# A change to a kernel

A Trainium2 kernel in Tile for eight cores. Each change is traced through the code before it is run; then its result is given, and at the end why.

## The inputs

From the reference program:

~~~python
kernel_name = 'mk_recurrent_d1_jaxref_r2_92911a'
~~~

The reference program's inputs, by name, type and shape, before any split over the cores:

~~~text
L0_attn_x: bfloat16 [4, 1024, 1024]
L0_attn_Wq: bfloat16 [1024, 1024]
L0_attn_Wk: bfloat16 [256, 1024]
L0_attn_Wv: bfloat16 [256, 1024]
L0_attn_Wo: bfloat16 [1024, 1024]
L0_ffn_in_gamma: bfloat16 [1024]
L0_ffn_in_beta: bfloat16 [1024]
L0_ffn_agg_w: bfloat16 [1024, 1024]
L0_ffn_agg_b: bfloat16 [1024]
L0_ffn_pn_gamma: bfloat16 [1024]
L0_ffn_pn_beta: bfloat16 [1024]
L0_ffn_d1_w: bfloat16 [1024, 4096]
L0_ffn_d1_b: bfloat16 [4096]
L0_ffn_d2_w: bfloat16 [4096, 1024]
L0_ffn_d2_b: bfloat16 [1024]
L0_ffn_bc_w: bfloat16 [1024, 1024]
L0_ffn_bc_b: bfloat16 [1024]
L0_ffn_gate_w: bfloat16 [1024, 1024]
L0_ffn_gate_b: bfloat16 [1024]
L0_ffn_out_gamma: bfloat16 [1024]
L0_ffn_out_beta: bfloat16 [1024]
~~~

## The kernel

This version passes the check below.

~~~python
import numpy as np
import concourse.bass as bass
import concourse.tile as tile
from concourse import bass_isa, mybir
from concourse.masks import make_identity
from concourse.libnrt import (
    PhysicalAddress,
    get_dma_mask_from_physical,
    logical_to_physical_core_id,
)
F32 = mybir.dt.float32
BF16 = mybir.dt.bfloat16
AF = mybir.ActivationFunctionType
OP = mybir.AluOpType
AX = mybir.AxisListType
RED = bass_isa.ReduceOp
ENG = mybir.EngineType
ALL8 = ("core_a", "core_b", "hbm")
GROUPS = [list(range(8))]
def input_shard_spec():
    return {
        "L0_attn_x": (("core_a", "core_b"), None, None),
        "L0_attn_Wq": ("hbm", None),
        "L0_attn_Wk": ("hbm", None),
        "L0_attn_Wv": ("hbm", None),
        "L0_attn_Wo": ("hbm", None),
        "L0_ffn_agg_w": (None, "hbm"),
        "L0_ffn_agg_b": ("hbm",),
        "L0_ffn_d1_w": (None, ALL8),
        "L0_ffn_d1_b": (ALL8,),
        "L0_ffn_d2_w": (ALL8, None),
        "L0_ffn_bc_w": (None, "hbm"),
        "L0_ffn_bc_b": ("hbm",),
        "L0_ffn_gate_w": (None, "hbm"),
        "L0_ffn_gate_b": ("hbm",),
        "L0_ffn_out_gamma": ("hbm",),
        "L0_ffn_out_beta": ("hbm",),
    }
def route(arm, rank):
    lg = arm.logical
    dst = logical_to_physical_core_id(lg - lg % 8 + rank, arm.node_id_4, trn_type="TRN2")
    pa = PhysicalAddress.from_phys(dst)
    return pa, get_dma_mask_from_physical(arm.pa.phys, dst)
def bits(mask):
    return bin(mask).count("1")
def pick(mask, n):
    out, got = 0, 0
    for e in range(16):
        if mask >> e & 1 and got < n:
            out |= 1 << e
            got += 1
    return out
def kernel(tc, ins, outs):
    nc = tc.nc
    out = outs[0]
    i = {k.replace("L0_attn_", "").replace("L0_ffn_", ""): v for k, v in ins.items()}
    i = {k: v[:] for k, v in i.items()}
    x = i["x"]
    x = x.rearrange("b t c -> (b t) c")
    V, S, G, T, SP = nc.vector, nc.scalar, nc.gpsimd, nc.tensor, nc.sync
    eye = nc.inline_tensor(
        np.repeat(np.repeat(np.eye(4, dtype=np.float32), 2, axis=0)[:, None, :], 128, axis=1), name="eye4"
    )
    gat = nc.dram_tensor("gat", [4, 1024, 1024], BF16)
    from contextlib import ExitStack
    with ExitStack() as es:
        pool = lambda name, bufs=1: es.enter_context(tc.sbuf_pool(name=name, bufs=bufs))
        const, work = pool("const"), pool("work", 2)
        pp = es.enter_context(tc.psum_pool(name="ps", bufs=1))
        CH = [(0, 1), (2, 3), (4, 5), (6,), (7,)]
        NC = len(CH)
        chunk = {t: c for c, ts in enumerate(CH) for t in ts}
        r_agg = const.tile([4, 8, 128], BF16, name="r_agg")
        r_d2 = [const.tile([32, 8, 128], BF16, name=f"r_d2_{k}") for k in range(4)]
        yo = [const.tile([128, 4, 128 * len(CH[c])], BF16, name=f"yo{c}") for c in range(NC)]
        r_st = [const.tile([128, 4, 2], F32, name=f"r_st{c}") for c in range(2)]
        cc = es.enter_context(
            tc.collective(
                replica_groups=GROUPS,
                shared_outs=[r_agg[:]] + [r[:] for r in r_d2] + [t[:] for t in yo] + [t[:] for t in r_st] + [gat[:]],
                sems=17 + NC,
            )
        )
        s_agg, s_d2, s_st = cc.sems[0], cc.sems[1:5], cc.sems[5:7]
        s_y, s_out = cc.sems[9 : 9 + NC], cc.sems[9 + NC : 17 + NC]
        sent_y, sent_out = cc.sems[7], cc.sems[8]
        pid = SP.partition_id()
        h = pid & 1
        xt = const.tile([128, 8, 1024], BF16, name="xt", tag="xt")
        xv = x.rearrange("(t p) c -> p t c", p=128)
        wq_n = const.tile([128, 4, 1024], BF16, name="wq_n", tag="natA")
        wk_n = const.tile([128, 1024], BF16, name="wk_n")
        wv_n = const.tile([128, 1024], BF16, name="wv_n")
        wo_n = const.tile([128, 4, 2, 512], BF16, name="wo_n")
        gw = const.tile([128, 8, 512], BF16, name="gw")
        aw = const.tile([128, 8, 512], BF16, name="aw", tag="natB")
        d1 = const.tile([128, 8, 512], BF16, name="d1", tag="d1")
        d2 = const.tile([128, 4, 1024], BF16, name="d2", tag="d2")
        bw = const.tile([128, 8, 512], BF16, name="bw")
        xh = const.tile([128, 8, 512], BF16, name="xh")
        kp = lambda w: w.rearrange("(k p) o -> p k o", p=128)
        gam = const.tile([128, 512], BF16, name="gam")
        bet = const.tile([128, 512], BF16, name="bet")
        rowv = lambda a: a.rearrange("(o f) -> o f", o=1)
        held = []
        def ld(o, in_):
            d = SP.dma_start(out=o, in_=in_)
            if held:
                tc.add_manual_dep(d.ins, held[0].ins.name, mybir.DependencyInfo(mybir.DependencyClass.Sync, mybir.DependencyReason.DATA), reason="keep the DMA queues short for the send")
            return d
        def load(o, in_, n):
            step = 8 // n
            for k in range(0, 8, step):
                ld(o[:, k : k + step], in_[:, k : k + step])
        def ld_x(t):
            ld(xt[:, t, :], xv[:, t, :])
        xr8 = const.tile([8, 128], BF16, name="xr8")
        ld(xr8[:], x[1023, :].rearrange("(k p) -> k p", p=128))
        load(aw[:], kp(i["agg_w"]), 4)
        ld_x(0)
        ld_x(1)
        ld(wk_n[:], i["Wk"])
        ld_x(2)
        ld_x(3)
        ld(wv_n[:], i["Wv"])
        wqv = i["Wq"].rearrange("(o p) c -> p o c", p=128)
        for o in range(4):
            ld(wq_n[:, o, :], wqv[:, o, :])
        def loads2():
            load(d1[:], kp(i["d1_w"]), 4)
            for o in range(4):
                ld(d2[:, o, :], kp(i["d2_w"])[:, o, :])
            for t in range(4, 8):
                ld_x(t)
        def loads3():
            load(gw[:], kp(i["gate_w"]), 4)
            load(bw[:], kp(i["bc_w"]), 4)
            ld(gb[:], rowv(i["gate_b"]))
            ld(bcb[:], rowv(i["bc_b"]))
            for t in range(0, 8, 2):
                ld(xh[:, t : t + 2, :], xv[:, t : t + 2, bass.ds(h * 512, 512)])
            ld(gam[:], rowv(i["out_gamma"]).broadcast_to([128, 512]))
            ld(bet[:], rowv(i["out_beta"]).broadcast_to([128, 512]))
            wov = i["Wo"].rearrange("(o p) c -> p o c", p=128)
            for o in range(0, 4, 2):
                ld(wo_n[:, o : o + 2, 0, :], wov[:, o : o + 2, bass.ds(h * 512, 512)])
                ld(wo_n[:, o : o + 2, 1, :], wov[:, o : o + 2, bass.ds(512 - h * 512, 512)])
        sel = const.tile([128, 4], F32, name="sel")
        SP.dma_start(out=sel[:], in_=eye[bass.ds(pid, 1), :, :].rearrange("o p f -> (o p) f"))
        prm = const.tile([48, 128], BF16, name="prm")
        row = 0
        at = {}
        for nm in ["in_gamma", "in_beta", "agg_b", "pn_gamma", "pn_beta", "d1_b", "d2_b"]:
            n = i[nm].shape[0] // 128
            S.dma_start(out=prm[row : row + n, :], in_=i[nm].rearrange("(k p) -> k p", p=128))
            at[nm] = (row, n)
            row += n
        gb = const.tile([1, 512], BF16, name="gb")
        bcb = const.tile([1, 512], BF16, name="bcb")
        rowv = lambda a: a.rearrange("(o f) -> o f", o=1)
        nh = const.tile([128, 8], F32, name="nh")
        V.memset(nh[:], -0.5)
        ident = const.tile([128, 128], BF16, name="ident")
        make_identity(nc, ident[:])
        inv_n = const.tile([128, 128], F32, name="inv_n")
        V.memset(inv_n[:], 1.0 / 1024)
        ones_b = const.tile([1, 128], BF16, name="ones_b")
        V.memset(ones_b[:], 1.0)
        m_band0 = const.tile([128, 128], BF16, name="m_band0")
        V.memset(m_band0[:], 1.0)
        G.affine_select(out=m_band0[:], in_=m_band0[:], pattern=[[-1, 128]], compare_op=OP.is_gt, fill=0.0, base=0, channel_multiplier=1)
        G.memset(m_band0[0:4, :], 1.0)
        def ps_s(shape, dt, name):
            return pp.tile(shape, dt, tag="S", bufs=2, name=name)
        def ps_acc(shape, dt, name):
            return pp.tile(shape, dt, tag="acc", bufs=2, name=name)
        def ps_mm(shape, dt, name):
            return pp.tile(shape, dt, tag="mm", bufs=1, name=name)
        alt = {"on": True, "k": 0}
        def ps_b(shape, dt, name):
            alt["k"] ^= 1
            if alt["k"] and (alt["on"] or not chain):
                return (ps_ch if not chain else ps_acc)(shape, dt, name)
            return ps_mm(shape, dt, name)
        def ps_ch(shape, dt, name):
            return pp.tile(shape, dt, tag="ch", bufs=1, name=name)
        prmT = const.tile([128, 48], F32, name="prmT")
        def params():
            ptp = ps_s([128, 48], BF16, "ptp")
            T.transpose(ptp[:], prm[:, :], ident[0:48, 0:48])
            V.tensor_copy(out=prmT[:], in_=ptp[:])
        P = lambda nm: prmT[:, at[nm][0] : at[nm][0] + at[nm][1]]
        perblk = lambda a, n: a.rearrange("p (k o) -> p k o", o=1).broadcast_to([128, a.shape[1], n])
        xnT = const.tile([128, 8, 1024], BF16, name="xnT")
        mr = const.tile([128, 8, 2], F32, name="mr")
        flip = [0]
        first_ops = []
        def evac(o, in_):
            flip[0] ^= 1
            if flip[0]:
                V.tensor_copy(out=o, in_=in_)
            else:
                S.copy(out=o, in_=in_)
        def ln_tile(t):
            st = work.tile([128, 2, 6], F32, name="st")
            for k in range(2):
                bn = V.bn_stats(out=st[:, k, :], in_=xt[:, t, k * 512 : k * 512 + 512])
                tc.add_manual_dep(bn.ins, first_ops[0].ins.name, mybir.DependencyInfo(mybir.DependencyClass.NoSync, mybir.DependencyReason.DATA), reason="the chain's start goes first")
            V.bn_aggr(out=mr[:, t, :], in_=st[:])
            V.tensor_scalar(out=mr[:, t, 1:2], in0=mr[:, t, 1:2], scalar1=1e-5, scalar2=None, op0=OP.add)
            G.tensor_tensor(out=mr[:, t, 1:2], in0=mr[:, t, 1:2], in1=nh[:, 0:1], op=OP.pow)
            xn_t = work.tile([128, 1024], BF16, name="xn_t")
            V.tensor_scalar(out=xn_t[:], in0=xt[:, t, :], scalar1=mr[:, t, 0:1], scalar2=mr[:, t, 1:2], op0=OP.subtract, op1=OP.mult)
            ps = ps_s([128, 8, 128], BF16, "tps")
            for k in range(8):
                T.transpose(ps[:, k, :], xn_t[:, k * 128 : k * 128 + 128], ident[:])
            S.copy(out=xnT[:, :, t * 128 : t * 128 + 128], in_=ps[:])
        def w_tr(src, dst):
            ps = ps_s([128, 8, 128], BF16, "tps")
            for k in range(8):
                T.transpose(ps[:, k, :], src(k), ident[:])
            evac(dst, ps[:])
        wkT = const.tile([128, 8, 128], BF16, name="wkT")
        wvT = const.tile([128, 8, 128], BF16, name="wvT")
        wqT = const.tile([128, 8, 4, 2, 64], BF16, name="wqT")
        woT = const.tile([128, 2, 4, 512], BF16, name="woT")
        th2 = const.tile([128, 2, 8, 4], F32, name="th2")
        th = th2[:, 0]
        def chain_ln(t2, n, dst, eps, twice=False):
            V.tensor_tensor(out=t2[:, 1], in0=t2[:, 0], in1=t2[:, 0], op=OP.mult)
            ps = ps_ch([128, 16 * n], F32, "cps")
            T.matmul(ps[:], lhsT=inv_n[:], rhs=t2.rearrange("p a k b -> p (a k b)"), start=True, stop=True)
            sm = work.tile([128, 2, n], F32, name=f"sm_{n}")
            V.tensor_reduce(out=sm[:], in_=ps[:].rearrange("p (a k b) -> p a b k", a=2, k=8), axis=AX.X, op=OP.add)
            m2 = work.tile([128, n], F32, name=f"m2_{n}")
            V.tensor_tensor(out=m2[:], in0=sm[:, 0], in1=sm[:, 0], op=OP.mult)
            if twice:
                V.tensor_tensor(out=m2[:], in0=sm[:, 1], in1=m2[:], op=OP.subtract)
                V.tensor_scalar(out=m2[:], in0=m2[:], scalar1=1.0 + eps[1], scalar2=eps[0] * eps[1], op0=OP.mult, op1=OP.add)
            else:
                V.scalar_tensor_tensor(out=m2[:], in0=sm[:, 1], scalar=eps, in1=m2[:], op0=OP.add, op1=OP.subtract)
            G.tensor_tensor(out=m2[:], in0=m2[:], in1=nh[:, 0:n], op=OP.pow)
            V.tensor_tensor(out=dst, in0=t2[:, 0], in1=sm[:, 0].rearrange("p (o b) -> p o b", o=1).broadcast_to([128, 8, n]), op=OP.subtract)
            return m2
        chain = []
        def stage(gap, cost):
            return lambda f: chain.append((gap, cost, f))
        def stats_mm(t2, n):
            V.tensor_tensor(out=t2[:, 1], in0=t2[:, 0], in1=t2[:, 0], op=OP.mult)
            ps = ps_ch([128, 16 * n], F32, "cps")
            T.matmul(ps[:], lhsT=inv_n[:], rhs=t2.rearrange("p a k b -> p (a k b)"), start=True, stop=True)
            sm = work.tile([128, 2, n], F32, name=f"sm_{n}")
            V.tensor_reduce(out=sm[:], in_=ps[:].rearrange("p (a k b) -> p a b k", a=2, k=8), axis=AX.X, op=OP.add)
            m2 = work.tile([128, n], F32, name=f"m2_{n}")
            V.tensor_tensor(out=m2[:], in0=sm[:, 0], in1=sm[:, 0], op=OP.mult)
            return sm, m2
        bcol = lambda a, k: a.rearrange("p (o b) -> p o b", o=1).broadcast_to([128, k, a.shape[1]])
        xl2 = const.tile([128, 2, 8, 1], F32, name="xl2")
        xz = const.tile([128, 8, 1], F32, name="xz")
        xln = const.tile([128, 8, 1], BF16, name="xln")
        identf = const.tile([128, 128], F32, name="identf")
        G.tensor_copy(out=identf[:], in_=ident[:])
        @stage(0.0, 0.1)
        def _():
            xps = ps_ch([128, 8], BF16, "xps")
            T.transpose(xps[:], xr8[:], ident[0:8, 0:8])
            V.tensor_copy(out=xl2[:, 0, :, 0], in_=xps[:])
        @stage(0.6, 0.2)
        def _():
            sm, m2 = stats_mm(xl2[:], 1)
            V.tensor_tensor(out=m2[:], in0=sm[:, 1], in1=m2[:], op=OP.subtract)
            V.tensor_scalar(out=m2[:], in0=m2[:], scalar1=1.0 + 1e-6, scalar2=1e-11, op0=OP.mult, op1=OP.add)
            G.tensor_tensor(out=m2[:], in0=m2[:], in1=nh[:, 0:1], op=OP.pow)
            V.tensor_tensor(out=xz[:], in0=xl2[:, 0], in1=bcol(sm[:, 0], 8), op=OP.subtract)
            params()
            V.scalar_tensor_tensor(out=xz[:], in0=xz[:], scalar=m2[:, 0:1], in1=perblk(P("in_gamma"), 1), op0=OP.mult, op1=OP.mult)
            first_ops.append(V.tensor_tensor(out=xln[:], in0=xz[:], in1=perblk(P("in_beta"), 1), op=OP.add))
        asb = const.tile([128, 4], F32, name="asb")
        @stage(1.6, 0.8)
        def _():
            aps = ps_ch([128, 4], F32, "aps")
            for m in range(4):
                for k in range(8):
                    T.matmul(aps[:, m : m + 1], lhsT=aw[:, k, m * 128 : m * 128 + 128], rhs=xln[:, k, :], start=k == 0, stop=k == 7)
            V.tensor_tensor(out=asb[:], in0=aps[:], in1=P("agg_b"), op=OP.add)
        atb = const.tile([4, 128], BF16, name="atb")
        @stage(0.4, 0.3)
        def _():
            ats = ps_ch([4, 128], F32, "ats")
            T.transpose(ats[:], asb[:], identf[:])
            V.tensor_copy(out=atb[:], in_=ats[:])
            inc = cc.remote_dma_broadcast_einops(r_agg[:], atb[:], remote_sem=s_agg, repeat="R p f -> S p R f")
            held[:] = [cc.last_trigger]
            loads2()
            held[:] = []
            cc.wait_inc(s_agg, inc, acquire=[r_agg[:]])
        pnb = const.tile([128, 8], BF16, name="pnb")
        d1b = const.tile([128, 4], F32, name="d1b")
        @stage(4.5, 0.3)
        def _():
            tps = ps_ch([128, 8, 4], F32, "thp")
            for r in range(8):
                T.matmul(tps[:, r, :], lhsT=r_agg[:, r, :], rhs=ident[0:4, 0:4], start=True, stop=True)
            V.tensor_copy(
                out=th.rearrange("p (h m) b -> p h m b", h=2),
                in_=tps[:].rearrange("p (b h) m -> p h m b", h=2),
            )
        def chain_step(step):
            tz = work.tile([128, 8, 4], F32, name="tzc")
            tT = work.tile([128, 8, 4], BF16, name="tT")
            rstd = []
            @stage(1.2, 0.25)
            def _():
                sm, m2 = stats_mm(th2[:], 4)
                V.tensor_tensor(out=tz[:], in0=th, in1=bcol(sm[:, 0], 8), op=OP.subtract)
                V.tensor_tensor(out=tT[:], in0=tz[:], in1=perblk(P("pn_gamma"), 4), op=OP.mult)
                V.scalar_tensor_tensor(out=m2[:], in0=sm[:, 1], scalar=1e-6, in1=m2[:], op0=OP.add, op1=OP.subtract)
                G.tensor_tensor(out=m2[:], in0=m2[:], in1=nh[:, 0:4], op=OP.pow)
                V.tensor_tensor(out=th, in0=th, in1=perblk(P("d2_b"), 4), op=OP.add)
                rstd.append(m2)
            if step == 0:
                @stage(0.3, 0.8)
                def _():
                    V.tensor_copy(out=pnb[:], in_=P("pn_beta"))
                    fps = ps_s([128, 4], F32, "fps")
                    for m in range(4):
                        for k in range(8):
                            T.matmul(fps[:, m : m + 1], lhsT=d1[:, k, m * 128 : m * 128 + 128], rhs=pnb[:, k : k + 1], start=k == 0, stop=k == 7)
                    V.tensor_tensor(out=d1b[:], in0=fps[:], in1=P("d1_b"), op=OP.add)
            hg = work.tile([128, 4, 4], BF16, name="hg")
            @stage(1.6, 0.8)
            def _():
                hps = ps_ch([128, 4, 4], F32, "hps")
                for m in range(4):
                    for k in range(8):
                        T.matmul(hps[:, m, :], lhsT=d1[:, k, m * 128 : m * 128 + 128], rhs=tT[:, k, :], start=k == 0, stop=k == 7)
                hs = work.tile([128, 4, 4], F32, name="hs")
                V.tensor_tensor(out=hs[:], in0=hps[:], in1=bcol(rstd[0][:], 4), op=OP.mult)
                V.tensor_tensor(out=hs[:], in0=hs[:], in1=perblk(d1b[:], 4), op=OP.add)
                S.activation(out=hg[:], in_=hs[:], func=AF.Gelu)
            ob = work.tile([32, 128], BF16, name="ob")
            o32 = work.tile([128, 32], BF16, name="o32")
            @stage(2.5, 0.8)
            def _():
                ops = ps_ch([128, 8, 4], F32, "ops")
                for n in range(8):
                    for m in range(4):
                        T.matmul(ops[:, n, :], lhsT=d2[:, m, n * 128 : n * 128 + 128], rhs=hg[:, m, :], start=m == 0, stop=m == 3)
                V.tensor_copy(out=o32[:], in_=ops[:].rearrange("p n b -> p (n b)"))
            @stage(0.5, 0.1)
            def _():
                tp2 = ps_ch([32, 128], BF16, "tp2")
                T.transpose(tp2[:], o32[:], ident[:])
                V.tensor_copy(out=ob[:], in_=tp2[:])
                inc = cc.remote_dma_broadcast_einops(r_d2[step][:], ob[:], remote_sem=s_d2[step], repeat="R p f -> S p R f")
                if step == 0:
                    held[:] = [cc.last_trigger]
                    loads3()
                    held[:] = []
                cc.wait_inc(s_d2[step], inc, acquire=[r_d2[step][:]])
            @stage(4.3, 0.3)
            def _():
                rps = ps_ch([128, 8, 4], F32, "rps")
                for r in range(8):
                    T.matmul(rps[:].rearrange("p n b -> p (n b)"), lhsT=r_d2[step][:, r, :], rhs=ident[0:32, 0:32], start=r == 0, stop=r == 7)
                V.tensor_tensor(out=th, in0=rps[:], in1=th, op=OP.add)
        for step in range(4):
            chain_step(step)
        BCh = const.tile([128, 512], BF16, name="BCh")
        @stage(1.3, 2.4)
        def _():
            tsel = const.tile([128, 8, 4], F32, name="tsel")
            V.tensor_tensor(out=tsel[:], in0=th, in1=sel[:].rearrange("p (o b) -> p o b", o=1).broadcast_to([128, 8, 4]), op=OP.mult)
            town = const.tile([128, 8], F32, name="town")
            V.tensor_reduce(out=town[:], in_=tsel[:], axis=AX.X, op=OP.add)
            trep = const.tile([128, 8, 128], BF16, name="trep")
            V.tensor_copy(out=trep[:], in_=perblk(town[:], 128))
            bps = ps_ch([128, 512], F32, "bps")
            for k in range(8):
                T.matmul(bps[:], lhsT=trep[:, k, :], rhs=bw[:, k, :], start=k == 0, stop=False)
            T.matmul(bps[:], lhsT=ones_b[:], rhs=bcb[:], start=False, stop=True)
            V.tensor_scalar(out=BCh[:], in0=bps[:], scalar1=0.5, scalar2=None, op0=OP.mult)
            clock["bc"] = True
        kT = const.tile([128, 1024], BF16, name="kT")
        qT = const.tile([128, 4, 1024], BF16, name="qT")
        va = const.tile([128, 8, 2, 65], BF16, name="va")
        G.memset(va[:], 1.0)
        vs = const.tile([128, 2, 65], BF16, name="vs")
        G.memset(vs[:], 0.0)
        def parts(alloc, mms, done, cost):
            st = {}
            def unit(j):
                if j == 0:
                    st["ps"] = alloc()
                for f in mms[j : j + 3]:
                    f(st["ps"])
                if j + 3 >= len(mms):
                    done(st["ps"])
            return [(cost * min(3, len(mms) - j), lambda j=j: unit(j)) for j in range(0, len(mms), 3)]
        def proj_k(c):
            return parts(
                lambda: ps_b([128, 512], F32, "kps"),
                [lambda ps, k=k: T.matmul(ps[:], lhsT=wkT[:, k, :], rhs=xnT[:, k, c * 512 : c * 512 + 512], start=k == 0, stop=k == 7) for k in range(8)],
                lambda ps: S.copy(out=kT[:, c * 512 : c * 512 + 512], in_=ps[:]), 0.27)
        def proj_v(c):
            def mm(ps, t):
                for k in range(8):
                    T.matmul(ps[:, t], lhsT=xnT[:, k, (c * 4 + t) * 128 : (c * 4 + t) * 128 + 128], rhs=wvT[:, k, :], start=k == 0, stop=k == 7)
            def done(ps):
                S.copy(out=va[:, c * 4 : c * 4 + 4, :, 0:64], in_=ps[:])
                if c == 0:
                    G.tensor_copy(out=vs[0:4], in_=va[0:4, 0])
            return parts(lambda: ps_b([128, 4, 2, 64], F32, "vps"), [lambda ps, t=t: mm(ps, t) for t in range(4)], done, 0.5)
        def proj_q(c, o):
            return parts(
                lambda: ps_b([128, 512], F32, "qps"),
                [lambda ps, k=k: T.matmul(ps[:], lhsT=wqT[:, k, o, :, :].rearrange("p a d -> p (a d)"), rhs=xnT[:, k, c * 512 : c * 512 + 512], start=k == 0, stop=k == 7) for k in range(8)],
                lambda ps: (evac if c == 0 else S.copy)(qT[:, o, c * 512 : c * 512 + 512], ps[:]), 0.27)
        def wq_tr(ob):
            ps = ps_s([128, 8, 128], BF16, "tps")
            for k in range(8):
                T.transpose(ps[:, k, :], wq_n[:, ob, k * 128 : k * 128 + 128], ident[:])
            o0, half = (2 * ob) % 4, ob // 2
            evac(wqT[:, :, o0 : o0 + 2, half, :], ps[:].rearrange("p k (a d) -> p k a d", a=2))
        m_diag = const.tile([128, 128], BF16, name="m_diag")
        G.memset(m_diag[:], 1.0)
        G.affine_select(out=m_diag[:], in_=m_diag[:], pattern=[[1, 128]], compare_op=OP.is_ge, fill=0.0, base=0, channel_multiplier=-1)
        m_band = const.tile([128, 128], BF16, name="m_band")
        G.memset(m_band[:], 1.0)
        G.affine_select(out=m_band[:], in_=m_band[:], pattern=[[-1, 128]], compare_op=OP.is_gt, fill=0.0, base=0, channel_multiplier=1)
        yn = [const.tile([128, len(CH[c]), 4, 128], BF16, name=f"yn{c}") for c in range(NC)]
        yT = [const.tile([128, 4, 128 * len(CH[c])], BF16, name=f"yT{c}") for c in range(NC)]
        rl = const.tile([128, NC, 4, 4], F32, name="rl")
        def attention(c, os):
            ts = CH[c]
            wide = len(os) == 2
            seg = []
            for p, o in enumerate(os):
                for kb in range(max(0, ts[0] - 4), ts[-1] + 1):
                    qs = [t for t in ts if kb <= t <= kb + 4]
                    seg.append((kb, qs[0], len(qs), False, o, p if wide else qs[0] - ts[0]))
                qs = [t for t in ts if t >= 5]
                if qs:
                    seg.append((0, qs[0], len(qs), True, o, p if wide else qs[0] - ts[0]))
            seg.sort(key=lambda s: -s[2])
            groups = []
            for s in seg:
                for g in groups:
                    if sum(x[2] for x in g) + s[2] <= 4:
                        g.append(s)
                        break
                else:
                    groups.append([s])
            left = [sum(1 for g in groups for s in g if s[5] <= p < s[5] + s[2]) for p in range(2)]
            st = {"begun": False}
            units = []
            def scores(grp):
                n = sum(s[2] for s in grp) * 128
                sc = ps_s([128, 2, 512], F32, "sc")
                pos = 0
                for kb, t0, nt, sink, o, _ in grp:
                    for e in range(2):
                        T.matmul(sc[:, e, pos : pos + nt * 128], lhsT=kT[e * 64 : e * 64 + 64, kb * 128 : kb * 128 + 128], rhs=qT[e * 64 : e * 64 + 64, o, t0 * 128 : (t0 + nt) * 128], start=True, stop=True)
                    pos += nt * 128
                pt = work.tile([128, 2, 512], BF16, name="pt", bufs=4)
                S.activation(out=pt[:, :, 0:n], in_=sc[:, :, 0:n], func=AF.Exp, scale=0.125)
                def masks():
                    if ("m", id(grp)) in st:
                        return
                    st["m", id(grp)] = True
                    dve(0.4)
                    pos = 0
                    for kb, t0, nt, sink, _, _ in grp:
                        for t in range(t0, t0 + nt):
                            blk = pt[:, :, pos : pos + 128]
                            m = m_diag if t == kb else m_band0 if kb == 0 else m_band
                            if sink or kb < t < kb + 4:
                                pass
                            elif c >= 1:
                                V.tensor_tensor(out=blk, in0=blk, in1=m[:].rearrange("p (o f) -> p o f", o=1).broadcast_to([128, 2, 128]), op=OP.mult)
                            elif t == kb:
                                G.affine_select(out=blk, in_=blk, pattern=[[0, 2], [1, 128]], compare_op=OP.is_ge, fill=0.0, base=0, channel_multiplier=-1)
                            elif t == kb + 4 and kb == 0:
                                G.tensor_tensor(out=blk, in0=blk, in1=m_band0[:].rearrange("p (o f) -> p o f", o=1).broadcast_to([128, 2, 128]), op=OP.mult)
                            elif t == kb + 4:
                                G.affine_select(out=blk, in_=blk, pattern=[[0, 2], [-1, 128]], compare_op=OP.is_gt, fill=0.0, base=0, channel_multiplier=1)
                            pos += 128
                st["f", id(grp)] = masks
                if clock["man"]:
                    after(0.9, masks)
                else:
                    masks()
                st[id(grp)] = pt
            def values(grp, last):
                if not st["begun"]:
                    st["acc"] = ps_acc([128, 2, 2, 65], F32, "acc")
                acc, pt = st["acc"], st[id(grp)]
                st["f", id(grp)]()
                pos = 0
                for kb, t0, nt, sink, _, p in grp:
                    for tt in range(p, p + nt):
                        left[tt] -= 1
                        for e in range(2):
                            rhs = vs[:, e, :] if sink else va[:, kb, e, :]
                            T.matmul(acc[:, tt, e, :], lhsT=pt[:, e, pos : pos + 128], rhs=rhs, start=not st["begun"], stop=left[tt] == 0, skip_group_check=True)
                            st["begun"] = True
                        pos += 128
                def norm():
                    dve(0.43)
                    o = os[0]
                    if wide:
                        r, dst = rl[:, c, o : o + 2, 0:2], yn[c][:, 0, o : o + 2, :]
                    else:
                        r, dst = rl[:, c, o, :].rearrange("p (t e) -> p t e", t=2), yn[c][:, :, o, :]
                    V.reciprocal(out=r, in_=acc[:, :, :, 64])
                    V.tensor_tensor(
                        out=dst.rearrange("p t (e d) -> p t e d", e=2),
                        in0=acc[:, :, :, 0:64],
                        in1=r.rearrange("p t (e x) -> p t e x", x=1).broadcast_to([128, 2, 2, 64]), op=OP.mult)
                if last and clock["man"] and os[-1] < 3:
                    after(0.3, norm)
                elif last:
                    norm()
            for gi, grp in enumerate(groups):
                n = sum(s[2] for s in grp)
                units.append((0.2 + n * 0.08, lambda grp=grp: scores(grp), 0.1 + n * 0.11, lambda grp=grp, last=gi == len(groups) - 1: values(grp, last)))
            return units
        slow = {}
        sl_m = const.tile([128, 512], F32, name="sl_m")
        sl_x = const.tile([128, 512], F32, name="sl_x")
        sl_b = const.tile([128, 128], F32, name="sl_b")
        def safe_rows(ps, c, t, e):
            if not slow:
                slow["s"] = const.tile([128, 6, 512], F32, name="sl_s", tag="d1")
                slow["p"] = const.tile([128, 6, 512], BF16, name="sl_p", tag="d2")
            sl_s, sl_p = slow["s"], slow["p"]
            kbs = list(range(max(0, t - 4), t + 1)) + ([0] if t >= 5 else [])
            n = len(kbs)
            hd = slice(e * 64, e * 64 + 64)
            low = -3.0e38
            for j, kb in enumerate(kbs):
                T.matmul(ps[:, j % 2, :], lhsT=kT[hd, kb * 128 : kb * 128 + 128], rhs=qT[hd, :, t * 128 : t * 128 + 128], start=True, stop=True)
                blk = sl_s[:, j, :].rearrange("p (o q) -> p o q", o=4)
                if kb == t - 4 == 0 and j == 0:
                    V.tensor_scalar(out=sl_b[:], in0=m_band0[:], scalar1=1.0, scalar2=-low, op0=OP.subtract, op1=OP.mult)
                    V.tensor_tensor(out=blk, in0=ps[:, j % 2, :].rearrange("p (o q) -> p o q", o=4), in1=sl_b[:].rearrange("p (o q) -> p o q", o=1).broadcast_to([128, 4, 128]), op=OP.add)
                    continue
                V.tensor_copy(out=sl_s[:, j, :], in_=ps[:, j % 2, :])
                if j == 5:
                    G.affine_select(out=blk, in_=blk, pattern=[[0, 4], [0, 128]], compare_op=OP.is_ge, fill=low, base=3, channel_multiplier=-1)
                elif kb == t:
                    G.affine_select(out=blk, in_=blk, pattern=[[0, 4], [1, 128]], compare_op=OP.is_ge, fill=low, base=0, channel_multiplier=-1)
                elif kb == t - 4:
                    G.affine_select(out=blk, in_=blk, pattern=[[0, 4], [-1, 128]], compare_op=OP.is_gt, fill=low, base=0, channel_multiplier=1)
            V.tensor_reduce(out=sl_m[:], in_=sl_s[:, 0:n, :].rearrange("p j f -> p f j"), axis=AX.X, op=OP.max)
            G.partition_all_reduce(sl_x[:], sl_m[:], 128, RED.max)
            V.tensor_tensor(out=sl_s[:, 0:n, :], in0=sl_s[:, 0:n, :], in1=sl_x[:].rearrange("p (j f) -> p j f", j=1).broadcast_to([128, n, 512]), op=OP.subtract)
            S.activation(out=sl_p[:, 0:n, :], in_=sl_s[:, 0:n, :], func=AF.Exp, scale=0.125)
            V.tensor_reduce(out=sl_m[:], in_=sl_p[:, 0:n, :].rearrange("p j f -> p f j"), axis=AX.X, op=OP.add)
            G.partition_all_reduce(sl_x[:], sl_m[:], 128, RED.add)
            V.reciprocal(out=sl_x[:], in_=sl_x[:])
            for j, kb in enumerate(kbs):
                T.matmul(ps[hd, 0, :], lhsT=va[:, kb, e, 0:64], rhs=sl_p[:, j, :], start=j == 0, stop=j == n - 1)
            V.tensor_tensor(out=yT[c][hd, :, (t - CH[c][0]) * 128 : (t - CH[c][0]) * 128 + 128], in0=ps[hd, 0, :].rearrange("p (o q) -> p o q", o=4), in1=sl_x[hd, :].rearrange("p (o q) -> p o q", o=4), op=OP.mult)
        okt = const.tile([128, 2, 4, 4], F32, name="okt")
        okm = const.tile([128, NC], F32, name="okm")
        unsafe = const.tile([1, NC], mybir.dt.int32, name="unsafe")
        flags = {}
        def check_rows(c):
            n = 2 * len(CH[c])
            r = rl[:, c, :, 0:n]
            ok = okt[:, :, :, 0:n]
            V.tensor_scalar(out=ok[:, 0], in0=r, scalar1=1e20, scalar2=None, op0=OP.is_le)
            V.scalar_tensor_tensor(out=ok[:, 1], in0=r, scalar=1e-30, in1=ok[:, 0], op0=OP.is_ge, op1=OP.mult)
            V.tensor_reduce(out=okm[:, c : c + 1], in_=ok[:, 1], axis=AX.XY, op=OP.min)
        def check_all(c0):
            ps = (ps_mm if alt["k"] and not chain else ps_ch)([1, 1], F32, "okps")
            T.matmul(ps[:], lhsT=okm[:, c0 : c0 + 1], rhs=inv_n[:, 0:1], start=True, stop=True)
            V.tensor_scalar(out=unsafe[:, c0 : c0 + 1], in0=ps[:], scalar1=0.1249, scalar2=None, op0=OP.is_lt)
        def guard(c):
            bad = nc.values_load(unsafe[0:1, c : c + 1], engines=[ENG.PE, ENG.Activation, ENG.DVE, ENG.Pool] + ([ENG.SP] if waiting else []), min_val=0, max_val=1)
            with tc.If(bad > 0):
                ps = ps_s([128, 2, 512], F32, "slps")
                for t in CH[c]:
                    for e in range(2):
                        safe_rows(ps, c, t, e)
        def y_tr(c):
            nt = len(CH[c])
            ps = ps_s([128, 4, nt, 128], BF16, "yps")
            for o in range(4):
                for t in range(nt):
                    T.transpose(ps[:, o, t, :], yn[c][:, t, o, :], ident[:])
            dve(0.3 * nt)
            V.tensor_copy(out=yT[c][:], in_=ps[:].rearrange("p o t q -> p o (t q)"))
        waiting = []
        def y_send(c):
            mine = waiting[:]
            waiting.clear()
            for arm in tc.SwitchCoreId([ENG.Pool, ENG.SP] if mine else [ENG.Pool]):
                pa, mask = route(arm, (arm.logical % 8) ^ 1)
                cc.remote_dma(yo[c][:], yT[c][:], remote_sem=s_y[c], local_sem=sent_y, pid=pa.pnc, routing_id=pa.rid, dma_engine_mask=mask)
                for t in mine:
                    if arm.logical % 8 == 0:
                        store(t)
            cc.wait_inc(s_y[c], 16, acquire=[yo[c][:]])
        uq = const.tile([128, 2, 8, 512], BF16, name="uq", tag="xt")
        u, xq = uq[:, 0], uq[:, 1]
        st2 = const.tile([128, 8, 2], F32, name="st2")
        sg = u
        def gate(t):
            def done(ps):
                S.activation(out=sg[:, t, :], in_=ps[:], func=AF.Tanh, scale=0.5)
                def vec():
                    dve(0.53)
                    V.tensor_scalar(out=sg[:, t, :], in0=sg[:, t, :], scalar1=1.0, scalar2=None, op0=OP.add)
                    V.tensor_scalar(out=xq[:, t, :], in0=xh[:, t, :], scalar1=mr[:, t, 0:1], scalar2=mr[:, t, 1:2], op0=OP.subtract, op1=OP.mult)
                    clock["gates"] += 1
                if clock["man"]:
                    after(0.8, vec)
                else:
                    vec()
            mms = [lambda ps: T.matmul(ps[:], lhsT=ones_b[:], rhs=gb[:], start=True, stop=False)]
            mms += [lambda ps, k=k: T.matmul(ps[:], lhsT=xnT[:, k, t * 128 : t * 128 + 128], rhs=gw[:, k, :], start=False, stop=k == 7) for k in range(8)]
            return parts(lambda: ps_b([128, 512], F32, "gps"), mms, done, 0.27)
        pair = lambda a: a.rearrange("p (o f) -> p o f", o=1).broadcast_to([128, 2, 512])
        def u_a(t):
            ut = u[:, t : t + 2, :]
            V.tensor_tensor(out=ut, in0=ut, in1=pair(BCh[:]), op=OP.mult)
            V.tensor_tensor(out=ut, in0=ut, in1=xq[:, t : t + 2, :], op=OP.add)
        def u_b(t):
            st = work.tile([128, 6], F32, name="st6")
            V.bn_stats(out=st[:], in_=u[:, t, :])
            V.bn_aggr(out=st2[:, t, :], in_=st[:])
        def stats(c):
            s2 = slice(4 * c, 4 * c + 4)
            for arm in tc.SwitchCoreId([ENG.Pool]):
                pa, mask = route(arm, (arm.logical % 8) ^ 1)
                cc.remote_dma(r_st[c][:], st2[:, s2, :], remote_sem=s_st[c], pid=pa.pnc, routing_id=pa.rid, dma_engine_mask=mask)
        def stats_in(c):
            s2 = slice(4 * c, 4 * c + 4)
            cc.wait_inc(s_st[c], 16, acquire=[r_st[c][:]], expected_ns=5000)
            own, oth = st2[:, s2, :], r_st[c]
            V.tensor_tensor(out=mu[:, s2], in0=own[:, :, 0], in1=oth[:, :, 0], op=OP.add)
            V.tensor_scalar(out=mu[:, s2], in0=mu[:, s2], scalar1=-0.5, scalar2=None, op0=OP.mult)
            V.tensor_tensor(out=df[:, s2], in0=own[:, :, 0], in1=oth[:, :, 0], op=OP.subtract)
            V.tensor_tensor(out=df[:, s2], in0=df[:, s2], in1=df[:, s2], op=OP.mult)
            V.tensor_tensor(out=rs[:, s2], in0=own[:, :, 1], in1=oth[:, :, 1], op=OP.add)
            V.tensor_scalar(out=rs[:, s2], in0=rs[:, s2], scalar1=0.5, scalar2=1e-6, op0=OP.mult, op1=OP.add)
            V.scalar_tensor_tensor(out=rs[:, s2], in0=df[:, s2], scalar=0.25, in1=rs[:, s2], op0=OP.mult, op1=OP.add)
            G.tensor_tensor(out=rs[:, s2], in0=rs[:, s2], in1=nh[:, 0:4], op=OP.pow)
            G.tensor_tensor(out=mu[:, s2], in0=mu[:, s2], in1=rs[:, s2], op=OP.mult)
        mu = const.tile([128, 8], F32, name="mu")
        rs = const.tile([128, 8], F32, name="rs")
        df = const.tile([128, 8], F32, name="df")
        g_tz = {}
        def g_a(t):
            for tt in (t, t + 1):
                V.tensor_scalar(out=u[:, tt, :], in0=u[:, tt, :], scalar1=rs[:, tt : tt + 1], scalar2=mu[:, tt : tt + 1], op0=OP.mult, op1=OP.add)
            ut = u[:, t : t + 2, :]
            V.tensor_tensor(out=ut, in0=ut, in1=pair(gam[:]), op=OP.mult)
        def g_b(t):
            ut = u[:, t : t + 2, :]
            V.tensor_tensor(out=ut, in0=ut, in1=pair(bet[:]), op=OP.add)
            def act():
                g_tz[t] = work.tile([128, 2, 512], BF16, name="tz", bufs=2)
                S.activation(out=g_tz[t][:], in_=ut, func=AF.Tanh)
                slack.insert(0, (clock["t"] + 1.4, 0.94, lambda: g_c(t)))
            after(clock["dv"] - clock["t"] + 0.15, act)
        def g_c(t):
            g_done.add(t)
            ut = u[:, t : t + 2, :]
            V.tensor_scalar(out=g_tz[t][:], in0=g_tz[t][:], scalar1=1.0, scalar2=None, op0=OP.add)
            V.tensor_tensor(out=ut, in0=g_tz[t][:], in1=ut, op=OP.mult)
        osb = const.tile([128, 8, 512], BF16, name="outsb", tag="natB")
        wo_p = const.tile([128, 4, 2, 4, 2, 64], BF16, name="wo_p", tag="natA")
        def wo_copy(ob):
            G.tensor_copy(out=wo_p[:, ob], in_=wo_n[:, ob].rearrange("p s (a o d) -> p s o a d", a=2, d=64))
        def wo_tr(ob):
            ps = ps_b([128, 2, 4, 128], BF16, "wops")
            for s in range(2):
                for o in range(4):
                    T.transpose(ps[:, s, o, :], wo_p[:, ob, s, o, :, :].rearrange("p a d -> p (a d)"), ident[:])
            S.copy(out=woT[:, :, :, ob * 128 : ob * 128 + 128], in_=ps[:])
        def out_proj(t):
            c = chunk[t]
            tt = t - CH[c][0]
            def done(ps):
                dve(0.94)
                V.tensor_tensor(out=u[:, t, :], in0=ps[:], in1=u[:, t, :], op=OP.mult)
                V.tensor_tensor(out=osb[:, t, :], in0=u[:, t, :], in1=xh[:, t, :], op=OP.add)
                pend.append((clock["t"] + 2.5, lambda: send_out(t)))
            def alloc():
                while t - t % 2 not in g_done:
                    (slack or later).pop(0)[-1]()
                return ps_b([128, 512], F32, "sps")
            mms = [
                lambda ps, s=s, o=o: T.matmul(ps[:], lhsT=(yT if s == 0 else yo)[c][:, o, tt * 128 : tt * 128 + 128], rhs=woT[:, s, o, :], start=s == 0 and o == 0, stop=s == 1 and o == 3)
                for s in range(2) for o in range(4)
            ]
            return parts(alloc, mms, done, 0.27)
        def store(t):
            rows = slice(t * 128, t * 128 + 128)
            cc.wait_inc(s_out[t], 56, acquire=[gat[:, rows, :]])
            SP.dma_start(out=out[0, rows, 512:1024], in_=gat[0, rows, 512:1024])
            SP.dma_start(out=out[1:4, rows, :], in_=gat[1:4, rows, :])
        def send_arm(arm, t, hold):
            rows = slice(t * 128, t * 128 + 128)
            src = osb[:, t, :]
            dst = lambda ap, b, h: ap[b, rows, h * 512 : h * 512 + 512]
            r = arm.logical % 8
            if r:
                pa, mask = route(arm, 0)
                cc.remote_dma(dst(gat, r // 2, r % 2), src, remote_sem=s_out[t], local_sem=sent_out, pid=pa.pnc, routing_id=pa.rid, dma_engine_mask=pick(mask, 8))
            else:
                SP.dma_start(out=dst(out, 0, 0), in_=src)
                if not hold:
                    store(t)
            if t == 7:
                cc.wait_inc(sent_y, 16 * NC, acquire_for_writing=[a[:] for a in yT], block_collective=True)
                if r:
                    cc.wait_inc(sent_out, 8 * 8, acquire_for_writing=[osb[:]], block_collective=True)
        def send_out(t):
            hold = t in (0, 2, 4) or clock["hold"]
            for arm in tc.SwitchCoreId([ENG.Pool, ENG.SP]):
                send_arm(arm, t, hold)
            if hold:
                waiting.append(t)
        COST = {}
        clock = {"t": 0.0, "chain": 0.0, "bc": False, "n": 0, "gates": 0, "u": 0, "dv": 0.0, "man": False, "hold": False}
        pend, later, g_done = [], [], set()
        slack = []
        def dve(cost):
            clock["dv"] = max(clock["dv"], clock["t"]) + cost
        def fill():
            while clock["dv"] <= clock["t"] + 0.2:
                k = next((k for k, q in enumerate(slack) if q[0] <= clock["t"]), None)
                if k is None:
                    return
                _, cost, f = slack.pop(k)
                dve(cost)
                f()
        def end_half(half):
            stats(half)
            def arrive():
                dve(0.6)
                stats_in(half)
                for t in (4 * half, 4 * half + 2):
                    slack.append((clock["t"] + 2.2, 1.25, lambda t=t: g_a(t)))
                    slack.append((clock["t"] + 2.2, 0.6, lambda t=t: g_b(t)))
            after(clock["dv"] - clock["t"] + 3.5, arrive)
        def push_u(k):
            slack.append((clock["t"], 1.2, lambda: u_a(2 * k)))
            slack.append((clock["t"], 0.68, lambda: u_b(2 * k)))
            def last():
                u_b(2 * k + 1)
                if k % 2:
                    after(clock["dv"] - clock["t"] + 0.1, lambda: end_half(k // 2))
            slack.append((clock["t"], 0.68, last))
        def after(dt, f):
            at_ = clock["t"] + dt
            k = len(later)
            while k and later[k - 1][0] > at_:
                k -= 1
            later.insert(k, (at_, f))
        def step_chain(most=99):
            while chain and most and clock["chain"] + chain[0][0] <= clock["t"] + 0.35:
                most -= 1
                gap, cost, f = chain.pop(0)
                f()
                clock["t"] += cost
                clock["chain"] = clock["t"]
        manual = ExitStack()
        def run(cost, f, *a):
            step_chain()
            if clock["bc"] and not clock["man"]:
                clock["man"] = True
                manual.enter_context(tc.manual_schedule(engines={ENG.DVE, ENG.Activation}))
            while clock["bc"] and 2 * clock["u"] + 2 <= clock["gates"]:
                push_u(clock["u"])
                clock["u"] += 1
            for q in (later, pend):
                while q and q[0][0] <= clock["t"]:
                    q.pop(0)[1]()
            if clock["man"]:
                fill()
            f(*a)
            clock["t"] += COST.get(clock["n"], cost)
            clock["n"] += 1
        def flush(hold=False):
            clock["hold"] = hold
            while pend:
                pend.pop(0)[1]()
            clock["hold"] = False
        def halve():
            V.tensor_scalar(out=gam[:], in0=gam[:], scalar1=0.5, scalar2=None, op0=OP.mult)
            V.tensor_scalar(out=bet[:], in0=bet[:], scalar1=0.5, scalar2=None, op0=OP.mult)
        marked = set()
        def mix(c, work_, carry=(), hold=True, pad=0.0):
            seq, late = [], list(carry)
            for cs, fs, cv, fv in A(c):
                seq.append((cs, fs))
                late.append((cv, fv))
                if len(late) > 2:
                    seq.append(late.pop(0))
            cv, fv = late[-1]
            def last():
                fv()
                check_rows(c)
                marked.add(c)
            late[-1] = (cv, last)
            if not hold:
                seq, late = seq + late, []
            total, work_total = sum(q[0] for q in seq), pad + sum(w[0] for ws in work_ for w in ws)
            state = {"done": 0.0}
            def attend():
                q = seq.pop(0)
                run(*q)
                state["done"] += q[0]
            spent = 0.0
            for ws in work_:
                for j, w in enumerate(ws):
                    if w[1] in (y_tr, check_all) and w[2] not in marked:
                        while w[2] not in marked:
                            attend()
                        for _ in range(2):
                            attend()
                    run(*w)
                    spent += w[0]
                    ahead = 0.2 if j == len(ws) - 1 else -0.3
                    while seq and state["done"] < total * spent / work_total + ahead:
                        attend()
            while seq:
                attend()
            return late
        A = lambda c: [u_ for os in (((0,), (1,), (2,), (3,)) if len(CH[c]) == 2 else ((0, 1), (2, 3))) for u_ in attention(c, os)]
        wtr = lambda w_n, dst: (0.9, w_tr, lambda k: w_n[:, k * 128 : k * 128 + 128], dst[:])
        def runs(units):
            for w in units:
                run(*w)
        flat = lambda ls: [w for l in ls for w in l]
        with tc.manual_schedule(engines={ENG.PE}):
            for _ in range(4):
                clock["t"] = clock["chain"] + chain[0][0]
                step_chain(1)
            run(1.0, ln_tile, 0)
            run(1.0, ln_tile, 1)
            run(*wtr(wk_n, wkT))
            run(1.0, ln_tile, 2)
            run(1.0, ln_tile, 3)
            run(*wtr(wv_n, wvT))
            runs(proj_k(0))
            runs(proj_v(0))
            for ob in range(4):
                run(0.7, wq_tr, ob)
            for o in range(4):
                runs(proj_q(0, o))
            alt["on"] = False
            first = [[(0.7, ln_tile, t)] for t in range(4, 8)] + [proj_k(1), proj_v(1)]
            q1 = [proj_q(1, o) for o in range(4)]
            gates = [gate(t) for t in range(8)]
            outs_ = [out_proj(t) for t in range(8)]
            one = lambda c, f, *a: [(c, f) + a]
            wt = [one(0.8, wo_tr, ob) for ob in range(4)]
            run(0.0, halve)
            held_ = mix(0, first + gates[0:1])
            for ob in range(4):
                run(0.0, wo_copy, ob)
            with tc.manual_schedule(engines={ENG.Pool, ENG.SP}):
                send = lambda c: [one(0.0, flush, True), one(0.5, guard, c), one(0.0, y_send, c)]
                held_ = mix(1, gates[1:2] + [one(0.6, y_tr, 0)] + gates[2:3] + [one(0.1, check_all, 0)] + gates[3:4] + send(0) + gates[4:8] + [wt[0], q1[0], wt[1], q1[1], wt[2], q1[2], wt[3]], held_)
                while chain:
                    clock["t"] = max(clock["t"], clock["chain"] + chain[0][0])
                    step_chain()
                held_ = mix(2, [one(0.1, check_all, 1), one(0.6, y_tr, 1), outs_[0], q1[3]] + send(1) + [outs_[1], outs_[2]], held_)
                held_ = mix(3, [one(0.1, check_all, 2), one(0.6, y_tr, 2), outs_[3][:2]] + send(2) + [outs_[3][2:], outs_[4]], held_)
                mix(4, [one(0.1, check_all, 3), one(0.4, y_tr, 3), outs_[5][:1]] + send(3) + [outs_[5][1:]], held_, False, 2.0)
                run(*outs_[6][0])
                run(*outs_[6][1])
                run(0.1, check_all, 4)
                run(0.4, y_tr, 4)
                run(0.0, flush, True)
                run(*outs_[6][2])
                run(0.5, guard, 4)
                run(0.0, y_send, 4)
                flush()
                runs(outs_[7])
                flush()
                manual.close()
~~~

## The check

Each version is built for the chip and then run in the instruction-level simulator with its race detector on. The run must end, and the outputs must be finite and agree with the reference within bounds. A version can fail by a data race, a semaphore race, a deadlock, NaN or inf, wrong values, a read of memory that it has not written, or a refusal by the build. The simulator fills memory that was never written with NaN and refuses most reads of bytes that still belong to an earlier tile. Tile gives a tile its slot at its first write; tiles of one tag take their slots in the order in which the code first writes them, while other ready work may be reordered; a deadlock over slots is found when the kernel is built. The race detector takes semaphore waits and drains, with what follows from them, as order. Queue order serves between TensorE's matmuls and transposes, except in the row-tile case below; on another engine it does not order a compute instruction's write after an earlier compute instruction's read, whatever the distance. It also counts as data races, when nothing orders them, two engines on one PSUM bank and 32-partition quadrant, reads included; two matmuls from different row tiles of one tiling mode into one bank and quadrant; and two Pool instructions in which different Q7 cores both read or both write the same 16 partitions, the cores being counted from each operand's start partition. A wait on an engine's compute instruction covers its earlier compute instructions. Most reads of SBUF or PSUM bytes last written under another tensor's name are refused, padding included.

## Change 1, to the kernel above

~~~diff
--- before.py
+++ after.py
@@ -116,8 +116,8 @@
             ld(xt[:, t, :], xv[:, t, :])
         xr8 = const.tile([8, 128], BF16, name="xr8")
         ld(xr8[:], x[1023, :].rearrange("(k p) -> k p", p=128))
+        ld_x(0)
         load(aw[:], kp(i["agg_w"]), 4)
-        ld_x(0)
         ld_x(1)
         ld(wk_n[:], i["Wk"])
         ld_x(2)
@@ -147,12 +147,12 @@
                 ld(wo_n[:, o : o + 2, 1, :], wov[:, o : o + 2, bass.ds(512 - h * 512, 512)])
         sel = const.tile([128, 4], F32, name="sel")
         SP.dma_start(out=sel[:], in_=eye[bass.ds(pid, 1), :, :].rearrange("o p f -> (o p) f"))
-        prm = const.tile([48, 128], BF16, name="prm")
+        prm = [const.tile([20, 128], BF16, name="prma"), const.tile([28, 128], BF16, name="prmb")]
         row = 0
         at = {}
         for nm in ["in_gamma", "in_beta", "agg_b", "pn_gamma", "pn_beta", "d1_b", "d2_b"]:
             n = i[nm].shape[0] // 128
-            S.dma_start(out=prm[row : row + n, :], in_=i[nm].rearrange("(k p) -> k p", p=128))
+            S.dma_start(out=prm[0][row : row + n, :] if row < 20 else prm[1][row - 20 : row - 20 + n, :], in_=i[nm].rearrange("(k p) -> k p", p=128))
             at[nm] = (row, n)
             row += n
         gb = const.tile([1, 512], BF16, name="gb")
@@ -185,10 +185,11 @@
         def ps_ch(shape, dt, name):
             return pp.tile(shape, dt, tag="ch", bufs=1, name=name)
         prmT = const.tile([128, 48], F32, name="prmT")
-        def params():
-            ptp = ps_s([128, 48], BF16, "ptp")
-            T.transpose(ptp[:], prm[:, :], ident[0:48, 0:48])
-            V.tensor_copy(out=prmT[:], in_=ptp[:])
+        def params(k):
+            n = (20, 28)[k]
+            ptp = ps_s([128, n], BF16, "ptp")
+            T.transpose(ptp[:], prm[k][:, :], ident[0:n, 0:n])
+            V.tensor_copy(out=prmT[:, 20 * k : 20 * k + n], in_=ptp[:])
         P = lambda nm: prmT[:, at[nm][0] : at[nm][0] + at[nm][1]]
         perblk = lambda a, n: a.rearrange("p (k o) -> p k o", o=1).broadcast_to([128, a.shape[1], n])
         xnT = const.tile([128, 8, 1024], BF16, name="xnT")
@@ -205,7 +206,8 @@
             st = work.tile([128, 2, 6], F32, name="st")
             for k in range(2):
                 bn = V.bn_stats(out=st[:, k, :], in_=xt[:, t, k * 512 : k * 512 + 512])
-                tc.add_manual_dep(bn.ins, first_ops[0].ins.name, mybir.DependencyInfo(mybir.DependencyClass.NoSync, mybir.DependencyReason.DATA), reason="the chain's start goes first")
+                if t:
+                    tc.add_manual_dep(bn.ins, first_ops[0].ins.name, mybir.DependencyInfo(mybir.DependencyClass.NoSync, mybir.DependencyReason.DATA), reason="the chain's start goes first")
             V.bn_aggr(out=mr[:, t, :], in_=st[:])
             V.tensor_scalar(out=mr[:, t, 1:2], in0=mr[:, t, 1:2], scalar1=1e-5, scalar2=None, op0=OP.add)
             G.tensor_tensor(out=mr[:, t, 1:2], in0=mr[:, t, 1:2], in1=nh[:, 0:1], op=OP.pow)
@@ -272,7 +274,7 @@
             V.tensor_scalar(out=m2[:], in0=m2[:], scalar1=1.0 + 1e-6, scalar2=1e-11, op0=OP.mult, op1=OP.add)
             G.tensor_tensor(out=m2[:], in0=m2[:], in1=nh[:, 0:1], op=OP.pow)
             V.tensor_tensor(out=xz[:], in0=xl2[:, 0], in1=bcol(sm[:, 0], 8), op=OP.subtract)
-            params()
+            params(0)
             V.scalar_tensor_tensor(out=xz[:], in0=xz[:], scalar=m2[:, 0:1], in1=perblk(P("in_gamma"), 1), op0=OP.mult, op1=OP.mult)
             first_ops.append(V.tensor_tensor(out=xln[:], in0=xz[:], in1=perblk(P("in_beta"), 1), op=OP.add))
         asb = const.tile([128, 4], F32, name="asb")
@@ -839,10 +841,12 @@
                 run(*w)
         flat = lambda ls: [w for l in ls for w in l]
         with tc.manual_schedule(engines={ENG.PE}):
-            for _ in range(4):
+            for k in range(4):
                 clock["t"] = clock["chain"] + chain[0][0]
                 step_chain(1)
-            run(1.0, ln_tile, 0)
+                if k == 1:
+                    params(1)
+                    ln_tile(0)
             run(1.0, ln_tile, 1)
             run(*wtr(wk_n, wkT))
             run(1.0, ln_tile, 2)
~~~

### Trace

1. Hunks in order.
 - `ld_x(0)` moves ahead of the `aw` loads (SP queue, tiles `xt` and `aw`).
 - `prm` [48,128] becomes `prma` [20,128] and `prmb` [28,128]; the loads choose by `row < 20`.
 - `params(k)` transposes one part through tag "S" into `prmT[:, 20*k : 20*k+n]`.
 - `ln_tile(0)` loses its NoSync dependency on `first_ops[0]`.
 - Stage 1 calls `params(0)`.
 - The opening loop calls `params(1)` and `ln_tile(0)` directly after stage 1, and `run(1.0, ln_tile, 0)` is removed. That call also added 1.0 to `clock["t"]`.

2. Parameter rows: in_gamma 0-7, in_beta 8-15, agg_b 16-19 make 20. Then pn_gamma 20-27, pn_beta 28-35, d1_b 36-39, d2_b 40-47 make 28 in `prmb` rows 0-27. Every row is loaded, and no entry straddles row 20. Stage 1 reads columns 0-15 and stage 2 reads 16-19, after `params(0)`. `pn_gamma` is first read in `chain_step(0)`, after `params(1)`. Closed by the column ranges.

3. Transposes: bf16 into bf16 PSUM, even counts 20 and 28, unit step, identities `ident[0:20,0:20]` and `ident[0:28,0:28]`, all from partition 0. Tag "S" takes ptp, ptp, then ln_tile(0)'s tps; each ptp is read by its copy immediately after. Legal. SBUF grows by 256 bytes.

4. Does `ln_tile(0)` on PE before `aps` block anything? Its transposes need `xt[:,0]`, DVE and Pool work, none of which needs stage 2. `xt` is loaded earlier in the code, so dropping the manual dependency loses only an ordering preference.

5. The lost 1.0 of clock: which emission points depend on it? `step_chain` emits a stage when `clock["chain"] + chain[0][0] <= clock["t"] + 0.35`. Two places need certain stages already emitted: `halve` and the gates need `loads3()`, and `guard(0)` allocates `sl_s` with `tag="d1"` and `sl_p` with `tag="d2"`, both pools of one buffer. Let t=0 after the four opening stages.

6. New timeline up to mix(0). ln1 ends 1.0, wtr 1.9, ln2 2.9, ln3 3.9, wtr 4.8. The receive stage fires (4.5 <= 5.15), t=5.1. After two proj_k units t=6.72: statistics, 6.97, then fps at once, 7.77. H0 (the d1 matmuls) fires at 9.81, t=10.61. O0 (the d2 matmuls) fires at 13.21, t=14.01. Send 0, with `loads3()`, fires at 14.71, t=14.81, before `proj_q(0,0)`. So `halve`, at 24.80, follows the loads. That suspicion closes.

7. Onward: receive 0 at 19.13, t=19.43; statistics 1 at 21.05, t=21.30; H1 at 22.65, t=23.45. mix(0) starts at 24.80. Attention chunk 0 has four groups of n=3 (0.44 and 0.43); work is 9.39. O1 at 25.94, t=26.74; send 1 at 27.44, t=27.54; receive 1 at 31.98, t=32.28; statistics 2 at 34.21, t=34.46; H2 at 36.21, t=37.01. mix(0) ends at 39.06.

8. mix(1): work 27.89, attention 7.61 including two carried values. Gate 1's first unit ends at 39.87; O2 fires, t=40.67; the unit ends 41.48; send 2, t=41.58; s 42.10; unit 42.91; value 43.34. `y_tr` 0 forces attends until chunk 0 is marked plus two: 43.78, 44.21, 44.73, 45.27. `y_tr` ends 45.87. Receive 2 fires, t=46.17. Gate 2 units end 46.98 and 47.79; statistics 3, t=48.04; unit 48.85. `check_all` ends 48.95.

9. Gate 3: unit 49.76; H3 fires (48.04+1.6 <= 50.11), t=50.56; units end 51.37 and 52.18. Attention done is 2.88, above 7.61*7.99/27.89+0.2=2.38, so nothing more is attended. `flush` costs 0.0. `run(0.5, guard, 0)` tests O3: 50.56+2.5=53.06 <= 52.53 is false. `guard(0)` is emitted first. At `y_send`, t=52.68: 53.06 <= 53.03 is still false. O3 is emitted only before gate 4's second unit.

10. Did the old text avoid this? With the extra 1.0 the receive fires at 4.9, one unit earlier, and the same walk gives H3 at 45.76 and O3 at 49.03, before gate 2's second unit. So the old guard followed every d2 reader, and the new one does not.

11. Consequence. `slow["p"] = const.tile([128, 6, 512], BF16, name="sl_p", tag="d2")` is first written by `S.activation(out=sl_p[:, 0:n, :], ...)` in the first guard. The tag has one slot, held by `d2` until all its accessors finish. O3's `lhsT=d2[:, m, n * 128 : n * 128 + 128]` is one of them. PE is in `tc.manual_schedule(engines={ENG.PE})`, so O3's matmuls follow guard(0)'s PE instructions, among them the values matmul on `rhs=sl_p[:, j, :]`. The guard waits for the slot, and the slot waits for O3 behind the guard. The cycle does not depend on `bad` at run time, since the If is scheduled as one unit.

12. `d1` escapes: H3, its last reader, comes before the guard.

13. Forecast: the operands and new buffers are sound, and the `loads3` order holds. The clock shift moves the last d2 read past the reuse of its slot, certain in code order, so a slot deadlock at the build is expected. The margin, 0.53 on hand-added costs, leaves modest doubt.

Verdict before the run: it deadlocks (chance of passing: 8 in 100).

### Result

The version deadlocked.

~~~text
concourse.bass_interp.DeadlockException: Deadlock detected!
Tile sl_p_1263 (needed by I-1260, BassTileConditionalBlock from kernel.py::584) is waiting for a slot of tag 'd2' of pool 'const' (bufs=1); all of that tag's slots are held by d2_128.
If the tiles on a line above must be live at the same time, raise bufs= for their tag or give some of them another tag.
Core 0, ins I-1326, BassTileSwitchBlock from kernel.py::601 deadlocked waiting for instruction I-1308, InstTensorTensor from kernel.py::566 to complete in instruction I-1326
Core 0, ins I-1326, BassTileSwitchBlock from kernel.py::601 deadlocked waiting for instruction I-1277, InstTensorTensor from kernel.py::566 to complete in instruction I-1326
Core 0, ins I-1326, BassTileSwitchBlock from kernel.py::601 deadlocked waiting for instruction I-1260, BassTileConditionalBlock from kernel.py::584 to start in instruction I-1326
Core 0, ins I-1839, InstRemoteWaitInc from kernel.py::607 deadlocked waiting for instruction I-1627, InstRemoteDMAHostgenTriggerAnt from kernel.py::603 to start in instruction I-1839
Core 0, ins I-1839, InstRemoteWaitInc from kernel.py::607 deadlocked waiting for instruction I-1602, InstRemoteDMAHostgenTriggerAnt from kernel.py::603 to start in instruction I-1839
~~~

## Trying a fix

Steps 9 to 11 found it: `sl_p_1263`, needed by the guard's conditional block I-1260, waits for the tag 'd2' slot held by `d2_128`, whose O3 matmuls follow on PE. A repair must restore the 1.0 lost with `run(1.0, ln_tile, 0)`, after the loop, whose assignments would overwrite an earlier addition.

~~~diff
--- before.py
+++ after.py
@@ -848,4 +848,5 @@
                     params(1)
                     ln_tile(0)
+            clock["t"] += 1.0
             run(1.0, ln_tile, 1)
             run(*wtr(wk_n, wkT))
~~~

The removed call fired no stage before adding its 1.0, and `COST` is empty, so every later emission point returns to that of the passing kernel. O3 then precedes `guard(0)` and the d2 slot is free for it. What stays new is the earlier `ld_x(0)`, the separate `params(1)`, the early `ln_tile(0)` without its NoSync dependency, the split `prm` tiles and 256 more bytes of SBUF, with about 3.5 KB estimated free. Tile orders their accesses, so the remaining risk is small. Chance of passing: 93 in 100.

The patched version passed the check.

The pass confirms that restoring the 1.0 removes the deadlock and that the SBUF total fits; it was not run on a chip, and the forecast's 3.5 KB of free space stays an estimate. The patch cures the fault by putting the emission order back. Restoring the 1.0 was one way to do that, not the only one as the "must" above says: any edit that emits O3 before `guard(0)`, or that takes `sl_p` off the slot of `d2`, removes the cycle. The patched order still rests on the hand-added costs, and no line enforces it. It gives up no part of the change: the earlier `ld_x(0)`, the split `prm` and the early `ln_tile(0)` stay, though no run tested any of them alone.

## Why change 1 failed

Two rules decide the case. By the check's description, a tile takes its slot at its first write. The slot of a one-slot tag is free only after the last accessor of the earlier tile, and `tc.manual_schedule(engines={ENG.PE})` keeps PE in written order. Before the change, the 1.0 that `run` added to `clock["t"]` kept the last `d2` reader ahead of `guard(0)`; no line of the kernel states that order. Without it the guard is emitted first: its block waits for the slot that `d2` holds, and O3, the last reader of `d2`, stands behind the block on PE.

On a chip. The build stops while the instructions are being ordered, so no program exists and nothing reaches a chip.

The trace in hindsight. The forecast was right. Step 9 decided it and step 11 drew the cycle; the result confirms tag `d2`, `sl_p` and the conditional block. The recount of steps 6 to 8 gives the same values (mix(0) from 24.80 to 39.06, work 27.89, attention 7.61), as do 53.06 against 52.53 and 53.03, and step 10's 45.76 and 49.03.

Step 5 is false in "both pools of one buffer": `sl_s` and `sl_p` use two tags of the single pool `const`, as the code shows and the message prints for `d2`. The conclusion is untouched.

The doubt over the hand-added costs in step 13 is settled by the deadlock, and the pass of the patched version supports step 10. No second fault showed; the patched version keeps the split parameters and the early `ln_tile(0)`.

To carry over. When a change removes or moves a call that advances an emission clock, replay the clock to each place where a one-slot tag is reused, and check that every reader of the old tile is still emitted before the new tile's first write on an engine held in written order.
